# A change to a kernel

A Trainium2 kernel in raw Bass. Each change is traced through the code before it is run; then its result is given, and at the end why.

## The inputs

The reference program's inputs, by name, type and shape:

~~~text
x: float32 [1250, 1024]
src: int32 [20000]
dst: int32 [20000]
L0_gnn_ln_in_g: float32 [1024]
L0_gnn_ln_in_b: float32 [1024]
L0_gnn_W1: float32 [1024, 512]
L0_gnn_b1: float32 [512]
L0_gnn_W2: float32 [512, 256]
L0_gnn_b2: float32 [256]
L0_gnn_layer_Wa: float32 [3, 256, 256]
L0_gnn_layer_ba: float32 [3, 256]
L0_gnn_layer_Wb: float32 [3, 256, 256]
L0_gnn_layer_bb: float32 [3, 256]
L0_gnn_layer_ng: float32 [3, 256]
L0_gnn_layer_nb: float32 [3, 256]
L0_gnn_Wd1: float32 [256, 512]
L0_gnn_bd1: float32 [512]
L0_gnn_Wd2: float32 [512, 1024]
L0_gnn_bd2: float32 [1024]
L0_gnn_out_g: float32 [1024]
L0_gnn_out_b: float32 [1024]
L1_gnn_W_self0: float32 [1024, 1024]
L1_gnn_W_neigh0: float32 [1024, 1024]
L1_gnn_b0: float32 [1024]
L1_gnn_W_self1: float32 [1024, 1024]
L1_gnn_W_neigh1: float32 [1024, 1024]
L1_gnn_b1: float32 [1024]
~~~

## The kernel

This version passes the check below. Parts that the changes do not touch are left out, as marked.

~~~python
import concourse.bass as bass
from concourse import mybir
ALU = mybir.AluOpType
ACT = mybir.ActivationFunctionType
AX = mybir.AxisListType
F32 = mybir.dt.float32
F32R = mybir.dt.float32r
BF16 = mybir.dt.bfloat16
F16 = mybir.dt.float16
I32 = mybir.dt.int32
N, E = 1250, 20000
D, H, B, LAYERS = 1024, 512, 256, 3
NT = 125
T = N // NT
# ... lines 15 to 17 left out
KD, KH, KB = D // 128, H // 128, B // 128
CH = 418
NCH = -(-N // CH)
NW = CH * NCH
EPS = 1e-5
HALVES = ((0, 0), (0, 1), (1, 0))
def raw(ap):
    return ap.bitcast(F32)
class Map:
    def __init__(self, nc, start):
        self.nc, self.at = nc, start
    def __call__(self, name, shape, dt):
        size = 2 if dt in (BF16, F16) else 4
        for n in shape[1:]:
            size *= n
        t = self.nc.alloc_sbuf_tensor_at(name, list(shape), dt, offset=self.at)
        self.at += -(-size // 32) * 32
        return t
def newton_rstd(dve, done, count, rstd, var_eps, root, scratch):
    dve.reciprocal(rstd, root).then_inc(done, 1)
    dve.wait_ge(done, count + 1)
    dve.tensor_tensor(scratch, rstd, rstd, ALU.mult).then_inc(done, 1)
    dve.wait_ge(done, count + 2)
    dve.tensor_tensor(scratch, scratch, var_eps, ALU.mult).then_inc(done, 1)
    dve.wait_ge(done, count + 3)
    dve.tensor_scalar(scratch, scratch, -0.5, 1.5, ALU.mult, ALU.add).then_inc(done, 1)
    dve.wait_ge(done, count + 4)
    dve.tensor_tensor(rstd, rstd, scratch, ALU.mult).then_inc(done, 1)
    dve.wait_ge(done, count + 5)
def carry_waits(eng, carried):
    eng.sem_inc(carried, 1)
def norm_stats(dve, step, count, stats, mean_var, var_eps, var_ready, halves, carried):
    for h, half in enumerate(halves):
        dve.bn_stats(stats[:, h, :], half).then_inc(step, 1)
    dve.wait_ge(step, count + len(halves))
    carry_waits(dve, carried)
    dve.bn_aggr(mean_var, stats).then_inc(step, 1)
    dve.wait_ge(step, count + len(halves) + 1)
    dve.tensor_scalar(var_eps, mean_var[:, 1:2], EPS, None, ALU.add).then_inc(var_ready, 1)
def norm_shift(dve, shift, mean_var, rstd, norm_ready):
    dve.scalar_tensor_tensor(out=shift, in0=mean_var[:, 0:1], scalar=-1.0, in1=rstd,
                             op0=ALU.mult, op1=ALU.mult).then_inc(norm_ready, 1)
def graph_block(nc, block, sem, io, s):
# ... lines 61 to 68 left out
    var_ready, root_ready, norm_ready, dve_step = (sem("var_ready"), sem("root_ready"),
        sem("norm_ready"), sem("dve_step"))
# ... lines 71 to 77 left out
    at = Map(nc, s.wide_at)
# ... lines 79 to 86 left out
    at = Map(nc, hot_at)
# ... lines 88 to 90 left out
    at = Map(nc, s.stage_at)
# ... lines 92 to 100 left out
    var_eps, root, rstd, shift = [[at(f"{n}{u}", [128, 1], F32) for u in range(2)]
                                  for n in ("var_eps", "root", "rstd", "shift")]
    scratch = at("scratch", [128, 1], F32)
# ... lines 104 to 109 left out
    w_f32 = nc.alloc_sbuf_tensor_at("w_first", [128, 1024], F32, offset=s.turned_at + 1024)
# ... lines 111 to 118 left out
    def _(sp):
# ... lines 120 to 122 left out
        for to, name in ((iota[0:EC, :], "iota"), (s.ident[:, :], "ident"), (s.ln_gb[:, :, :], "ln_gb")):
# ... lines 124 to 126 left out
        for n in range(2):
            if n:
                sp.wait_ge(w_ready, n)
            sp.dma_start(w_f32[:, :], io["w_units"][n, :, :]).then_inc(w_in, 16)
        def send_turned(i, u):
# ... lines 132 to 135 left out
            sp.dma_start(raw(s.at_[0:NT, :, bass.ds(t * NT, NT)]), at_stage[u][0:NT, :, :]).then_inc(at_placed[u], 16)
        def send_eye(i, u):
            t = 2 * i + u
            sp.wait_ge(at_placed[u], 16 * i + 32)
            carry_waits(sp, s.carried)
# ... lines 141 to 154 left out
    def _(act):
        xt_view = [p[:, 0:4 * NT].rearrange("p (k n) -> p k n", k=4) for p in ps_x]
        at_view = [p[0:NT, 0:4 * NT].rearrange("p (k n) -> p k n", k=4) for p in ps_a]
        def take_root(t, u):
            act.wait_ge(var_ready, t + 1)
            act.activation(root[u][0:NT, :], var_eps[u][0:NT, :], ACT.Sqrt).then_inc(root_ready, 1)
        def norm_tile(i, u, last):
            t = 2 * i + u
            act.wait_ge(norm_ready, t + 1)
            act.wait_ge(x_in[u], 16 * i + 16)
            act.wait_ge(xhat_read, t + 1)
            act.activation(xhat[0:NT, :], x_rows[u][0:NT, :], ACT.Identity, bias=shift[u][0:NT, :],
                           scale=rstd[u][0:NT, :]).then_inc(xhat_ready, 1)
# ... lines 168 to 170 left out
        def read_counts(i, u):
            t = 2 * i + u
            act.wait_ge(counts_done, t + 1)
            for b, (c0, c1) in enumerate(COLS):
                act.activation(counts[u][0:NT, c0:c1], ps_counts[b][0:NT, 0:c1 - c0], ACT.Identity,
                               accum_out=deg_part[0:NT, b, bass.ds(t, 1)]).then_inc(counts_out, 1)
        def affine(i, u):
# ... lines 178 to 180 left out
            for k in range(KD):
                act.activation(xt_f32[:, k, :], xt_view[k // 4][:, k % 4, :], ACT.Identity,
                               bias=s.ln_gb[:, 1, k:k + 1], scale=s.ln_gb[:, 0, k:k + 1]).then_inc(xt_affine, 1)
# ... lines 184 to 192 left out
        for u in range(2):
            act.sem_inc(at_stored[u], 16)
            act.sem_inc(at_placed[u], 16)
# ... lines 196 to 204 left out
        def tile(i, u, load, ahead):
            t = 2 * i + u
            read_counts(i, u)
            norm_tile(i + u, 1 - u, not load)
            if ahead:
                take_root(t + 2, u)
            affine(i, u)
            stage_turned(i + u - 1, 1 - u)
# ... lines 213 to 224 left out
    def _(pool):
        pool.memset(zeros[0:EC, :], 0.0).then_inc(zeroed, 1)
        pool.memset(raw(s.at_[:, :, N:NW]), 0.0).then_inc(zeroed, 1)
        for hl in range(2):
            pool.memset(raw(s.xn[:, hl, :, N:NW]), 0.0).then_inc(zeroed, 1)
        for n in range(2):
            pool.wait_ge(w_in, 16 * (n + 1))
            pool.tensor_copy(s.wring[:, n, 0, :], w_f32[:, :]).then_inc(w_hi, 1)
# ... lines 233 to 235 left out
        def split(t):
            cols = bass.ds(t * NT, NT)
            pool.wait_ge(xt_affine, KD * (t + 2))
            pool.tensor_copy(s.xn[:, 0, :, cols], xt_f32[:, :, :]).then_inc(xt_hi, 1)
# ... lines 240 to 242 left out
        def add_eye(i, u):
# ... lines 244 to 246 left out
            pool.tensor_tensor(eye_block[u][0:NT, :], at_stage[u][0:NT, bass.ds(t, 1), :].rearrange("p a n -> p (a n)"),
                               s.ident[0:NT, 0:NT], ALU.add).then_inc(at_eye, 1)
        pool.sem_inc(xt_split, 1)
        for u in range(2):
            pool.sem_inc(eye_placed[u], 16)
        pool.sem_inc(at_eye, 2)
# ... lines 253 to 262 left out
    def _(dve):
# ... lines 264 to 268 left out
        def normalizer(t, u):
            dve.wait_ge(var_ready, t + 1)
            dve.wait_ge(root_ready, t + 1)
# ... lines 272 to 274 left out
        def hot(t):
            first, last, before = load_range(dve, t)
            with dve.Fori(first, last) as q:
                step = q + before
                slot = dve.snap(step & (RING - 1))
                dve.wait_ge(hot_free, step)
# ... lines 281 to 306 left out
        up, down, last, first, width, before = [row[0:1, j * T:(j + 1) * T] for j in range(6)]
# ... lines 308 to 310 left out
        dve.tensor_scalar(first, down, -1.0, float(Q), ALU.mult, ALU.add).then_inc(rng_step, 1)
# ... lines 312 to 315 left out
        dve.tensor_tensor(width, last, first, ALU.subtract).then_inc(rng_step, 1)
# ... lines 317 to 319 left out
        for t in range(1, T):
            dve.tensor_tensor(before[:, t:t + 1], before[:, t - 1:t], width[:, t - 1:t], ALU.add).then_inc(rng_step, 1)
            n += 1
            dve.wait_ge(rng_step, n)
        dve.tensor_copy(ranges_i[0:1, 0:T], first).then_inc(ranges, 1)
        dve.tensor_copy(ranges_i[0:1, T:2 * T], last).then_inc(ranges, 1)
        dve.scalar_tensor_tensor(out=ranges_i[0:1, 2 * T:3 * T], in0=before, scalar=float(Q), in1=first,
                                 op0=ALU.add, op1=ALU.subtract).then_inc(ranges, 1)
# ... lines 328 to 340 left out
        dve.tensor_tensor(s.deg[0:NT, :], deg_part[0:NT, 0, :], deg_part[0:NT, 1, :], ALU.add).then_inc(deg_step, 1)
        dve.wait_ge(deg_step, 1)
        dve.tensor_tensor(s.deg[0:NT, :], s.deg[0:NT, :], deg_part[0:NT, 2, :], ALU.add).then_inc(deg_step, 1)
# ... lines 344 to 346 left out
        dve.reciprocal(s.deg_inv[0:NT, :], s.deg[0:NT, :]).then_inc(deg_step, 1)
    @block.tensor
    def _(pe):
# ... lines 350 to 355 left out
        pe.sem_inc(hot_free, Q + RING - 1)
        pe.sem_inc(hot_ready, Q - 1)
        pe.sem_inc(xhat_read, 1)
        pe.sem_inc(xt_affine, KD)
        pe.sem_inc(at_out, 3)
# ... lines 361 to 363 left out
        def count(t):
            first, last, before = load_range(pe, t)
# ... lines 366 to 368 left out
            with pe.Fori(first, last) as q:
                step = q + before
                slot = pe.snap(step & (RING - 1))
                pe.wait_ge(hot_ready, step)
# ... lines 373 to 382 left out
        def turn_norm(t):
            pe.wait_ge(xhat_ready, t + 1)
            pe.wait_ge(xt_affine, KD * (t + 1))
# ... lines 386 to 410 left out
def encoder_block(nc, block, sem, io, s):
# ... lines 412 to 421 left out
    at = Map(nc, s.stage_at)
    w_f32 = at("w_f32", [128, 1024], F32)
# ... lines 424 to 432 left out
    at = Map(nc, s.xn_at)
# ... lines 434 to 449 left out
    GROUPS = ((0, EARLY), (EARLY, T))
# ... lines 451 to 461 left out
    def _(sp):
        sp.dma_start(s.biases[:, :], io["biases"]).then_inc(vec_in, 16)
        for i in range(LAYERS):
            sp.dma_start(bb_row[0:NT, i, :], io["bb"][i:i + 1, :].to_broadcast([NT, B])).then_inc(vec_in, 16)
        for n in range(2, UNITS):
            if n >= 3:
                sp.wait_ge(w_ready, n)
            sp.dma_start(w_f32[:, :], io["w_units"][n, :, :]).then_inc(w_in, 16)
# ... lines 470 to 474 left out
        sp.dma_start(w_f32[:, :], io["Wd2"][2 * 128:3 * 128, :]).then_inc(wd_in[2], 16)
# ... lines 476 to 478 left out
    def _(pool):
        def halves(n, slot):
            pool.wait_ge(w_in, 16 * (n + 1))
            carry_waits(pool, s.carried)
            pool.tensor_copy(s.wring[:, slot, 0, :], w_f32[:, :]).then_inc(w_hi, 1)
# ... lines 484 to 486 left out
        def layer(i, last):
# ... lines 488 to 494 left out
        pool.sem_inc(w_in, 32)
        pool.sem_inc(w_hi, 2)
        pool.sem_inc(w_ready, 2)
        pool.sem_inc(h_added, 2)
# ... lines 499 to 502 left out
        for k in range(KH):
            hi, lo = [s.w_self[:, h, k * D:(k + 1) * D] for h in range(2)]
            pool.wait_ge(wd_hi, k + 1)
            pool.tensor_tensor(lo, wd_f32[k % 3][:, :], raw(hi), ALU.subtract).then_inc(wd_ready, 1)
    @block.scalar
    def _(act):
        def relu(n, j, bias):
            act.wait_ge(z_mm, n + 1)
            act.wait_ge(z_split, n + 1)
            carry_waits(act, s.carried)
            act.activation(act_out[j % 2][:, :], ps_z[j % 2][:, 0:CH], ACT.Relu,
                           bias=s.biases[:, bass.ds(bias, 1)]).then_inc(z_out, 1)
# ... lines 515 to 520 left out
        def turned(i, t):
            act.wait_ge(t_mm, T * i + t + 1)
            act.wait_ge(h_added, T * i + t + 1)
            carry_waits(act, s.carried)
            for k in range(KB):
                act.activation(z_new[t % 2][:, k, :], ps_t[t % 2][:, k * NT:(k + 1) * NT], ACT.Relu,
                               bias=s.biases[:, bass.ds(NB + KB * i + k, 1)],
                               scale=s.biases[:, bass.ds(NG + KB * i + k, 1)]).then_inc(t_out, 1)
        def roots(i, group):
            lo, hi = GROUPS[group]
            act.wait_ge(b_var, 2 * i + group + 1)
            act.activation(b_rt[0:NT, lo:hi], b_ve[0:NT, lo:hi], ACT.Sqrt).then_inc(b_root, 1)
# ... lines 533 to 540 left out
        def wd2_high(k):
            hi = s.w_self[:, 0, k * D:(k + 1) * D]
            act.wait_ge(wd_in[k % 3], 16 * (k // 3 + 1))
            act.activation(hi, wd_f32[k % 3][:, :], ACT.Copy).then_inc(wd_hi, 1)
        def layer(i, last):
# ... lines 546 to 565 left out
        for j in range(ZC):
            act.wait_ge(z_mm, KH * NCH + j + 1)
            k, cols = chunk(j)
            act.activation(h_f32[:, k, cols], ps_z[j % 2][:, 0:CH], ACT.Identity,
                           bias=s.biases[:, B2 + k:B2 + k + 1]).then_inc(z_out, 1)
# ... lines 571 to 578 left out
    def _(dve):
        def split(n, dst_hi, dst_lo, src):
            dve.wait_ge(z_out, n + 1)
            dve.tensor_copy(dst_hi, src).then_inc(z_hi, 1)
            dve.wait_ge(z_hi, n + 1)
            dve.tensor_tensor(dst_lo, src, raw(dst_hi), ALU.subtract).then_inc(z_split, 1)
        def g_low(i, t):
            dve.wait_ge(g_hi, T * i + t + 1)
            dve.tensor_tensor(gn[0:NT, 1, t, :], ps_g[t % 4][0:NT, 0:B], raw(gn[0:NT, 0, t, :]),
                              ALU.subtract).then_inc(g_lo, 1)
        def h_low(i, t):
            dve.wait_ge(h_hi, T * i + t + 1)
            dve.tensor_tensor(ht[:, 1, :, nodes(t)], h_f32[:, :, nodes(t)], raw(ht[:, 0, :, nodes(t)]),
                              ALU.subtract).then_inc(h_ready, 1)
# ... lines 593 to 599 left out
        def variances(i, group):
            lo, hi = GROUPS[group]
            dve.wait_ge(b_stats, T * i + hi)
            carry_waits(dve, s.carried)
            for t in range(lo, hi):
                dve.bn_aggr(b_mv[0:NT, t, :], b_st[0:NT, t, :]).then_inc(b_step, 1)
            dve.wait_ge(b_step, (T + 10) * i + hi + 5 * group)
            dve.tensor_scalar(b_ve[0:NT, lo:hi], b_mv[0:NT, lo:hi, 1], EPS, None, ALU.add).then_inc(b_var, 1)
        def normalize(i, group):
            lo, hi = GROUPS[group]
            dve.wait_ge(b_var, 2 * i + group + 1)
            dve.wait_ge(b_root, 2 * i + group + 1)
            newton_rstd(dve, b_step, (T + 10) * i + hi + 5 * group, b_rs[0:NT, lo:hi], b_ve[0:NT, lo:hi],
                        b_rt[0:NT, lo:hi], b_scr[0:NT, lo:hi])
            for t in range(lo, hi):
                dve.tensor_scalar(zb[0:NT, t, :], zb[0:NT, t, :], b_mv[0:NT, t, 0:1], b_rs[0:NT, t:t + 1],
                                  ALU.subtract, ALU.mult).then_inc(b_norm, 1)
        def layer(i, last):
            for j in range(ZC):
                k, cols = chunk(j)
# ... lines 620 to 647 left out
        def split_wide(j):
            k, c = j % KH, j // KH
            hi, lo = [s.wide[:, hl, k, c * CH:(c + 1) * CH] for hl in range(2)]
            split(ZD + j, hi, lo, act_out[j % 2][:, :])
        dve.sem_inc(z_split, 2)
        dve.wait_ge(vec_in, 16 * (1 + LAYERS))
        for landed, count in s.turned_landed:
            dve.wait_ge(landed, count)
        with dve.Fori(0, KH // 2) as i:
            for j in range(2 * NCH):
                cols = bass.ds((j % NCH) * CH, CH)
                hi, lo = [s.wide[:, hl, bass.ds(2 * i + j // NCH, 1), cols] for hl in range(2)]
                hi, lo = [x.rearrange("p a n -> p (a n)") for x in (hi, lo)]
                split(2 * NCH * i + j, hi, lo, act_out[j % 2][:, :])
        for j in range(ZC):
            k, cols = chunk(j)
# ... lines 664 to 670 left out
    def _(pe):
# ... lines 672 to 689 left out
        def with_counts(i, j):
            m, cols = chunk(j)
# ... lines 692 to 707 left out
        def turn(i, lo, hi):
            for t in range(lo, hi):
# ... lines 710 to 716 left out
        def last_dense(c):
            wd1 = s.wring[:, SLOT[UNIT_WD1], :, :].rearrange("p h (k m) -> p h k m", k=KB)
            cols = slice(c * CH, (c + 1) * CH)
            pe.wait_ge(h_ready, T * (LAYERS - 1) + min(T, -(-(c + 1) * CH // NT)))
            for m in range(KH):
                j = KH * c + m
                pe.wait_ge(z_split, ZD + j + 1)
                mm = dense(ps_z[j % 2][:, 0:CH], lambda h, k: wd1[:, h, k, m * 128:(m + 1) * 128],
                           lambda h, k: ht[:, h, k, cols], KB)
                mm.then_inc(z_mm, 1)
        def layer(i, last):
# ... lines 728 to 744 left out
            pe.sem_inc(w_free, 1)
        with pe.Fori(0, KH // 2) as i:
            for u in range(2):
                w = s.wring[:, u, :, :].rearrange("p h (k m) -> p h k m", k=KD)
                pe.wait_ge(w_ready, 2 * i + u + 1)
                for c in range(NCH):
                    j = u * NCH + c
                    cols = slice(c * CH, (c + 1) * CH)
                    pe.wait_ge(z_split, 2 * NCH * i + j + 1)
                    mm = dense(ps_z[j % 2][:, 0:CH], lambda h, k: w[:, h, k, :], lambda h, k: s.xn[:, h, k, cols], KD)
                    mm.then_inc(z_mm, 1)
                pe.wait_ge(z_mm, 2 * NCH * i + (u + 1) * NCH)
                pe.sem_inc(w_free, 1)
# ... lines 758 to 761 left out
        for j in range(ZC):
            m, cols = chunk(j)
            if j >= 2:
                pe.wait_ge(z_out, done + j - 1)
            mm = dense(ps_z[j % 2][:, 0:CH], lambda h, k: w2[:, h, k, m * 128:(m + 1) * 128],
                       lambda h, k: s.wide[:, h, k, cols], KH)
            mm.then_inc(z_mm, 1)
        pe.wait_ge(z_mm, done + ZC)
        pe.sem_inc(w_free, 1)
        pe.wait_ge(w_ready, UNIT_WA + 1)
        for t in range(T):
            pe.wait_ge(z_split, done + 2 + KB * (((t + 1) * NT - 1) // CH + 1))
            if t >= 4:
                pe.wait_ge(g_lo, t - 3)
            g_tile(t, weights(SLOT[UNIT_WA], 0))
        pe.wait_ge(g_mm, T)
        pe.sem_inc(w_free, 1)
        for landed, count in s.turned_landed:
            pe.wait_ge(landed, count)
# ... lines 781 to 794 stand in the diff
    gain_row, bias_row = at("gain_row", [128, D], F32), at("bias_row", [128, D], F32)
    bd_f32 = at("bd_f32", [128, D], F32)
# ... lines 797 to 808 stand in the diff
        for u in range(2):
            sp.dma_start(xr[u][0:NT, :], io["x"][u * NT:(u + 1) * NT, :]).then_inc(x_in[u], 16)
        sp.dma_start(gain_row[0:NT, :], io["out_g"].to_broadcast([NT, D])).then_inc(row_in, 16)
# ... lines 812 to 818 stand in the diff
                t = 2 * i + u
                sp.wait_ge(xo_ready, t + 1)
# ... lines 821 to 941 stand in the diff
            for c in range(2):
                out = banks[2 * (t % 2) + c][0:NT, :]
                for h in range(2):
                    pe.matmul(out, ones[0:1, 0:NT], bd[0:1, h, 512 * c:512 * c + 512], start=(h == 0), stop=False)
                for k in range(KH):
                    for p, (a, b) in enumerate(HALVES):
                        mm = pe.matmul(out, s.wide[:, a, k, t * NT:(t + 1) * NT],
                                       s.w_self[:, b, k * D + 512 * c:k * D + 512 * c + 512],
# ... lines 950 to 957 stand in the diff
    a_in = [sem("a_in0"), sem("a_in1")]
    o_mm, o_biased, o_resid, o_done, o_relu = (sem("o_mm"), sem("o_biased"), sem("o_resid"),
        sem("o_done"), sem("o_relu"))
    o_out = [sem("o_out0"), sem("o_out1")]
    res_in = [sem("res_in0"), sem("res_in1")]
    w_in, w_hi, w_ready = [sem("sw_in0"), sem("sw_in1")], sem("sw_hi"), sem("sw_ready")
    f_step, f_var, f_root, f_norm, f_normed = sem("f_step"), sem("f_var"), sem("f_root"), sem("f_norm"), sem("f_normed")
    g = nc.alloc_sbuf_tensor_at("g_rows", [128, 2, T, 512], F32R, offset=s.g_at)
    at = Map(nc, s.late_at)
# ... lines 967 to 975 stand in the diff
    f_mv = at("f_mv", [128, 2], F32)
    f_ve, f_rt, f_sc = [at(f"f_{n}", [128, 1], F32) for n in ("ve", "rt", "sc")]
    f_rs, f_sh = [[at(f"f_{n}{u}", [128, 1], F32) for u in range(2)] for n in ("rs", "sh")]
    assert at.at <= nc.sbuf_usable_end, at.at
    ps_t, ps_g, ps_self, ps_a = s.banks[0:2], s.banks[2:4], s.banks[4:6], s.banks[6:8]
    HF = T // 2
    PHASES = [(l, hf, agg) for l in range(2) for hf in range(2) for agg in range(2)]
    def counted(phase):
# ... lines 984 to 991 stand in the diff
                src = io["x2_dram"] if l == 0 else io["h1_dram"]
# ... lines 993 to 1000 stand in the diff
                        sp.wait_ge(turned, l * T + t + 1)
                        sp.dma_start(rows[u][0:NT, :], src[bass.ds((t + 2) * NT, NT), :]).then_inc(rows_in[u], 16)
            if agg:
                with sp.Fori(0, HF) as i:
                    for u in range(2):
                        t = 2 * i + u
                        sp.wait_ge(o_mm, o0 + t + 1)
                        sp.dma_start(raw(a_st[u][0:NT, :, :]),
                                     io["at_dram"][bass.ds(t, 1), :, :, :].rearrange("a p k d -> p (a k) d"))\
                          .then_inc(a_in[u], 16)
                        if l == 1:
                            sp.wait_ge(o_out[u], 16 * (T + 1) + 16 * HF * hf + 16 * i)
                            sp.dma_start(res[u][0:NT, 0, :], io["x2_dram"][bass.ds(t * NT, NT), 512 * hf:512 * hf + 512])\
                              .then_inc(res_in[u], 16)
# ... lines 1015 to 1017 left out
    def _(pool):
        for phase, (l, hf, agg) in enumerate(PHASES):
            if phase == 0:
                continue
            w = io["w_self" if agg else "w_neigh"]
            to = s.w_self if agg else s.w_neigh
            for u in range(2):
                pool.dma_start(w_f32[u][:, :], w[l, hf, u]).then_inc(w_in[u], 16)
            if phase >= 2:
                pool.wait_ge(h_used, T * (phase - 1) + 2)
            for k in range(KD):
                u = k % 2
                c = KD * (phase - 1) + k
                hi, lo = [to[:, h, k * 512:(k + 1) * 512] for h in range(2)]
                pool.wait_ge(w_in[u], 16 * (c // 2 + 1))
                pool.tensor_copy(hi, w_f32[u][:, :]).then_inc(w_hi, 1)
                pool.wait_ge(w_hi, c + 1)
                pool.tensor_tensor(lo, w_f32[u][:, :], raw(hi), ALU.subtract).then_inc(w_ready, 1)
                pool.wait_ge(w_ready, c + 1)
                if k + 2 < KD:
                    pool.dma_start(w_f32[u][:, :], w[l, hf, k + 2]).then_inc(w_in[u], 16)
    def through(eng, phase, stage, tile):
# ... lines 1040 to 1042 left out
        with eng.Fori(0, HF - 1) as i:
# ... lines 1044 to 1052 left out
    def _(act):
        def stage(phase, i, u):
            n0, g0, o0 = counted(phase)
            t = 2 * i + u
            cols = bass.ds(t * NT, NT)
            if phase % 4 == 0:
                l = phase // 4
                act.wait_ge(turned, l * T + t + 1)
                carry_waits(act, s.carried)
                for b in range(2):
                    act.activation(ht[:, 4 * b:4 * b + 4, cols],
# ... lines 1064 to 1067 left out
            carry_waits(act, s.carried)
            act.activation(st[u][:, 0, :, :], ht[:, :, cols], ACT.Copy).then_inc(st_hi, 1)
        def tile(phase, i, u):
            l, hf, agg = PHASES[phase]
            n0, g0, o0 = counted(phase)
            t = 2 * i + u
            rows_t = bass.ds(t * NT, NT)
            if not agg:
                act.wait_ge(h_used, n0 + t + 3)
                carry_waits(act, s.carried)
                act.activation(g[0:NT, 0, bass.ds(t, 1), :].rearrange("p a n -> p (a n)"), ps_g[u][0:NT, :],
                               ACT.Copy).then_inc(g_hi, 1)
            elif l == 0:
                act.wait_ge(o_done, o0 + t + 3)
                act.activation(o[u][0:NT, :], o[u][0:NT, :], ACT.Relu).then_inc(o_relu, 1)
                act.wait_ge(o_relu, o0 + t + 1)
                act.dma_start(io["h1_dram"][rows_t, 512 * hf:512 * hf + 512], o[u][0:NT, :]).then_inc(o_out[u], 16)
            elif hf == 0:
                act.wait_ge(o_done, o0 + t + 3)
                act.dma_start(io["y_dram"][rows_t, :], o[u][0:NT, :]).then_inc(o_out[u], 16)
            else:
                act.wait_ge(f_var, t + 1)
                act.activation(f_rt[0:NT, :], f_ve[0:NT, :], ACT.Sqrt).then_inc(f_root, 1)
                act.wait_ge(f_norm, t + 1)
                for h, y in enumerate((res[u][0:NT, 1, :], o[u][0:NT, :])):
                    act.activation(rows[u][0:NT, 512 * h:512 * h + 512], y, ACT.Identity, bias=f_sh[u][0:NT, :],
                                   scale=f_rs[u][0:NT, :]).then_inc(f_normed, 1)
                act.wait_ge(f_normed, 2 * t + 2)
                act.dma_start(io["out"][rows_t, :], rows[u][0:NT, :]).then_inc(o_out[u], 16)
        act.wait_ge(bias_in, 32)
        for u in range(2):
            act.sem_inc(o_out[u], 16)
        act.sem_inc(ht_ready, 1)
# ... lines 1101 to 1105 left out
    def _(dve):
        def stage(phase, i, u):
# ... lines 1108 to 1110 left out
            dve.tensor_tensor(st[u][:, 1, :, :], ht[:, :, bass.ds(t * NT, NT)], raw(st[u][:, 0, :, :]),
                              ALU.subtract).then_inc(st_ready, 1)
        def tile(phase, i, u):
            l, hf, agg = PHASES[phase]
            n0, g0, o0 = counted(phase)
            t = 2 * i + u
            if not agg:
                hi, lo = [g[0:NT, h, bass.ds(t, 1), :].rearrange("p a n -> p (a n)") for h in range(2)]
                dve.wait_ge(g_hi, g0 + t + 1)
                dve.tensor_tensor(lo, ps_g[u][0:NT, :], raw(hi), ALU.subtract).then_inc(g_lo, 1)
                return
            dve.wait_ge(h_used, n0 + t + 3)
            dve.wait_ge(o_out[u], 16 * (HF * (o0 // T) + i) + 16)
            dve.tensor_tensor(o[u][0:NT, :], ps_self[u][0:NT, :], b_rows[0:NT, l, 512 * hf:512 * hf + 512],
                              ALU.add).then_inc(o_biased, 1)
            dve.wait_ge(o_biased, o0 + t + 1)
            if l == 1:
                n = HF * hf + (1 + hf) * i + (1 + hf)
                dve.wait_ge(res_in[u], 16 * n)
                dve.tensor_tensor(o[u][0:NT, :], o[u][0:NT, :], res[u][0:NT, 0, :], ALU.add).then_inc(o_resid, 1)
                dve.wait_ge(o_resid, T * hf + t + 1)
            dve.wait_ge(o_mm, o0 + t + 3)
            dve.scalar_tensor_tensor(out=o[u][0:NT, :], in0=ps_a[u][0:NT, :], scalar=s.deg_inv[0:NT, bass.ds(t, 1)],
                                     in1=o[u][0:NT, :], op0=ALU.mult, op1=ALU.add).then_inc(o_done, 1)
            if l == 1 and hf == 1:
                dve.wait_ge(o_done, o0 + t + 3)
                norm_stats(dve, f_step, 8 * t, f_st[0:NT, :, :], f_mv[0:NT, :], f_ve[0:NT, :], f_var,
                           [res[u][0:NT, 1, :], o[u][0:NT, :]], s.carried)
                dve.wait_ge(f_var, t + 1)
                dve.wait_ge(f_root, t + 1)
                newton_rstd(dve, f_step, 8 * t + 3, f_rs[u][0:NT, :], f_ve[0:NT, :], f_rt[0:NT, :], f_sc[0:NT, :])
                norm_shift(dve, f_sh[u][0:NT, :], f_mv[0:NT, :], f_rs[u][0:NT, :], f_norm)
        dve.sem_inc(g_lo, 2)
        dve.sem_inc(o_done, 2)
        dve.wait_ge(bias_in, 32)
# ... lines 1146 to 1148 left out
    def _(pe):
        def turn(l, i, u):
            t = 2 * i + u
            pe.wait_ge(rows_in[u], 16 * (HF * l + i) + 16)
            pe.wait_ge(ht_ready, 2 * (l * T + t) + 1)
            for k in range(KD):
                mm = pe.transpose(ps_t[k // 4][:, (k % 4) * NT:(k % 4 + 1) * NT],
                                  rows[u][0:NT, k * 128:(k + 1) * 128], s.ident[0:NT, 0:NT])
            mm.then_inc(turned, 1)
        def product(out, u, w):
            for k in range(KD):
                for p, (a, b) in enumerate(HALVES):
                    mm = pe.matmul(out, st[u][:, a, k, :], w[:, b, k * 512:(k + 1) * 512],
                                   start=(k == 0 and p == 0), stop=(k == KD - 1 and p == 2))
            return mm
        def tile(phase, i, u):
            l, hf, agg = PHASES[phase]
            n0, g0, o0 = counted(phase)
            t = 2 * i + u
            pe.wait_ge(st_ready, n0 + t + 1)
            if not agg:
                pe.wait_ge(g_lo, g0 + t + 1)
                product(ps_g[u][0:NT, :], u, s.w_neigh).then_inc(h_used, 1)
                return
            pe.wait_ge(o_done, o0 + t + 1)
            product(ps_self[u][0:NT, :], u, s.w_self).then_inc(h_used, 1)
            pe.wait_ge(g_lo, g0 + 2)
            pe.wait_ge(a_in[u], 16 * (HF * (o0 // T) + i) + 16)
            for k in range(T):
                for h in range(2):
                    mm = pe.matmul(ps_a[u][0:NT, :], a_st[u][0:NT, k, :], g[0:NT, h, k, :],
                                   start=(k == 0 and h == 0), stop=(k == T - 1 and h == 1))
            mm.then_inc(o_mm, 1)
# ... lines 1182 to 1184 left out
        pe.sem_inc(h_used, 2)
        pe.sem_inc(o_mm, 2)
        for phase in range(len(PHASES)):
            if phase > 0:
                pe.wait_ge(w_ready, KD * phase)
# ... lines 1190 to 1192 left out
def places(nc):
    s = Places()
    at = Map(nc, -(-nc.sbuf_base // 32) * 32)
    s.ident = at("ident", [128, 128], F32)
    s.deg_inv = at("deg_inv", [128, T], F32)
    s.deg = at("deg", [128, T], F32)
    s.ln_gb = at("ln_gb", [128, 2, KD], F32)
    s.biases = at("biases", [128, 4 + 2 + 3 * 2 * LAYERS + 4], F32)
    s.wide_at = at.at
    s.wide = at("wide", [128, 2, KH, NW], F32R)
    s.wide_end = s.at_at = at.at
    s.at_ = at("a_turned", [128, T, NW], F32R)
    s.xn_at = at.at
    s.xn = at("x_norm", [128, 2, KD, NW], F32R)
    s.ring_at = at.at
    s.wring = at("weight_slots", [128, 2, 2, 1024], F32R)
    s.stage_at = at.at
    s.g_at = s.wide_at
# ... lines 1211 to 1217 stand in the diff
def layout(inputs):
    import numpy as np
    a = {name: np.asarray(v) for name, v in inputs.items()}
    g = {name[len("L0_gnn_"):]: v for name, v in a.items() if name.startswith("L0_gnn_")}
    def cols(v):
        return v.reshape(-1, 128).T
    def pair(first, second):
        return np.stack([first, second]).reshape(2, KB, 128, B).transpose(2, 0, 1, 3).reshape(1, 128, 1024)
    empty = np.zeros((B, B), np.float32)
    out = {
        "x": a["x"],
        "src_t": a["src"].reshape(C, EC).T,
        "dst_t": a["dst"].reshape(C, EC).T,
        "pair_weights": np.broadcast_to(np.stack([np.arange(C) // 2 + 1, Q - np.arange(C) // 2])
# ... lines 1232 to 1234 left out
        "biases": np.concatenate([cols(g["b1"]), cols(g["b2"])] + [cols(g[n]) for n in
                                 ("layer_ba", "layer_ng", "layer_nb")] + [cols(g["bd1"])], 1),
        "bb": g["layer_bb"],
        "w_units": np.concatenate([
            g["W1"].reshape(KD, 128, KH, 128).transpose(2, 1, 0, 3).reshape(KH, 128, 1024),
# ... lines 1240 to 1245 left out
        "w_self": np.stack([a["L1_gnn_W_self0"], a["L1_gnn_W_self1"]]).reshape(2, KD, 128, 2, 512).transpose(0, 3, 1, 2, 4),
        "w_neigh": np.stack([a["L1_gnn_W_neigh0"], a["L1_gnn_W_neigh1"]]).reshape(2, KD, 128, 2, 512).transpose(0, 3, 1, 2, 4),
        "sage_b": np.stack([a["L1_gnn_b0"], a["L1_gnn_b1"]]),
        "ln_gb": np.stack([cols(g["ln_in_g"]), cols(g["ln_in_b"])], 1),
    }
    return {name: np.ascontiguousarray(v) for name, v in out.items()}
def program(nc, io):
    s = places(nc)
    for stage in (graph_block, encoder_block, decoder_block, sage_block):
        with nc.Block() as block:
            stage(nc, block, nc.alloc_semaphore, io, s)
def kernel(**inputs):
# ... lines 1258 to 1262 left out
    io = {name: nc.dram_tensor(name, a.shape, mybir.dt.from_np(a.dtype), kind="ExternalInput").ap()
          for name, a in arrays.items()}
    for name, shape in (("at_dram", (T, NT, T, NT)), ("x2_dram", (N, D)), ("h1_dram", (N, D)), ("y_dram", (N, 512))):
        io[name] = nc.dram_tensor(name, shape, F32, kind="Internal").ap()
    io["out"] = nc.dram_tensor("out", (N, D), F32, kind="ExternalOutput").ap()
# ... lines 1268 to 1270 left out
~~~

## The check

Each version is built for the chip and then run in the instruction-level simulator with its race detector on. The run must end, and the outputs must be finite and agree with the reference within bounds. A version can fail by a data race, a semaphore race, a deadlock, NaN or inf, wrong values, a read of memory that it has not written, or a refusal by the build. The simulator fills memory that was never written with NaN and refuses most reads of bytes that still belong to an earlier tile. The race detector takes semaphore waits and drains, with what follows from them, as order. Queue order serves between TensorE's matmuls and transposes, except in the row-tile case below; on another engine it does not order a compute instruction's write after an earlier compute instruction's read, whatever the distance. It also counts as data races, when nothing orders them, two engines on one PSUM bank and 32-partition quadrant, reads included; two matmuls from different row tiles of one tiling mode into one bank and quadrant; and two Pool instructions in which different Q7 cores both read or both write the same 16 partitions, the cores being counted from each operand's start partition. A wait on an engine's compute instruction covers its earlier compute instructions. Most reads of SBUF or PSUM bytes last written under another tensor's name are refused, padding included.

## Change 1, to the kernel above

~~~diff
--- before.py
+++ after.py
@@ -781,14 +781,12 @@
         over_layers(pe, layer)
 def decoder_block(nc, block, sem, io, s):
     x_in = [sem("dx_in0"), sem("dx_in1")]
-    row_in, bias_split, bias_hi, ones_set = sem("row_in"), sem("bias_split"), sem("bias_hi"), sem("ones_set")
-    y_mm, y_added, xo_ready, y_scaled, y2_added = (sem("y_mm"), sem("y_added"), sem("xo_ready"),
-        sem("y_scaled"), sem("y2_added"))
-    step = [sem("dec_step1"), sem("dec_step2")]
-    var_ready = [sem("dec_var1"), sem("dec_var2")]
-    root_ready = [sem("dec_root1"), sem("dec_root2")]
-    norm_ready = [sem("dec_norm1"), sem("dec_norm2")]
-    normed = [sem("dec_normed1"), sem("dec_normed2")]
+    row_in, bias_split, bias_hi, const_set = sem("row_in"), sem("bias_split"), sem("bias_hi"), sem("const_set")
+    y_mm, y_added, xo_ready, z1_ready, z2_ready = (sem("y_mm"), sem("y_added"), sem("xo_ready"),
+        sem("z1_ready"), sem("z2_ready"))
+    mean_ready, sq_ready, root_ready, rstd_step, rstd_ready = [[sem(f"dec_{n}{j}") for j in range(2)]
+        for n in ("mean_ready", "sq_ready", "root_ready", "rstd_step", "rstd_ready")]
+    shift_ready, x2_ready = sem("shift_ready"), sem("x2_ready")
     x2_out = [sem("x2_out0"), sem("x2_out1")]
     wn_in, wn_hi, wn_ready = [sem("wn_in0"), sem("wn_in1")], sem("wn_hi"), sem("wn_ready")
     at = Map(nc, s.late_at)
@@ -797,12 +795,27 @@
     bd = at("bd", [128, 2, D], F32R)
     ones = at("ones", [128, 128], F32R)
     ones_f32 = at("ones_f32", [128, 128], F32)
-    xr, xo, y, x2 = [[at(f"{n}{u}", [128, D], F32) for u in range(2)] for n in ("dec_x", "dec_xo", "dec_y", "dec_x2")]
-    small = [[{n: at(f"dec_{n}_{j}_{u}", [128, 2, 6] if n == "st" else [128, 2 if n == "mv" else 1], F32)
-               for n in ("st", "mv", "ve", "rt", "rs", "sh", "sc")} for u in range(2)] for j in range(2)]
+    eps = at("eps", [128, 1], F32)
+    xr, xo, y, z, x2 = [[at(f"{n}{u}", [128, D], F32) for u in range(2)]
+                        for n in ("dec_x", "dec_xo", "dec_y", "dec_z", "dec_x2")]
+    squares = at("squares", [128, D], F32)
+    y_sum = [at(f"y_sum{u}", [128, 2], F32) for u in range(2)]
+    z_sum = [at(f"z_sum{u}", [128, 1], F32) for u in range(2)]
+    minus_mean, square_sum, var_eps, root, rstd, scratch = [
+        [[at(f"dec_{n}{j}{u}", [128, 1], F32) for u in range(2)] for j in range(2)]
+        for n in ("minus_mean", "square_sum", "var_eps", "root", "rstd", "scratch")]
+    shift = [at(f"dec_shift{u}", [128, 1], F32) for u in range(2)]
     w_f32 = [at(f"wn_f32_{u}", [128, 512], F32) for u in range(2)]
-    assert at.at <= nc.sbuf_usable_end
+    assert at.at <= nc.sbuf_usable_end, at.at - nc.sbuf_usable_end
     banks = s.banks
+    def by_pairs(eng, tile):
+        tile(0, 0, True)
+        tile(0, 1, False)
+        with eng.Fori(1, T // 2) as i:
+            for u in range(2):
+                tile(i, u, False)
+    def before(i, u):
+        return (i, 0) if u else (i - 1, 1)
     @block.sync
     def _(sp):
         sp.dma_start(bd_f32[0:1, :], io["bd2"]).then_inc(row_in, 16)
@@ -812,7 +825,7 @@
         sp.dma_start(bias_row[0:NT, :], io["out_b"].to_broadcast([NT, D])).then_inc(row_in, 16)
         def store(i, u):
             t = 2 * i + u
-            sp.wait_ge(normed[1], t + 3)
+            sp.wait_ge(x2_ready, t + 3)
             sp.dma_start(io["x2_dram"][bass.ds(t * NT, NT), :], x2[u][0:NT, :]).then_inc(x2_out[u], 16)
         with sp.Fori(0, T // 2 - 1) as i:
             for u in range(2):
@@ -821,121 +834,123 @@
                 sp.wait_ge(y_added, 2 * t + 2)
                 sp.dma_start(xr[u][0:NT, :], io["x"][bass.ds((t + 2) * NT, NT), :]).then_inc(x_in[u], 16)
                 store(i, u)
+        for layer in range(2):
+            sp.dma_start(s.sage_bias[0:NT, layer, :], io["sage_b"][layer:layer + 1, :].to_broadcast([NT, D]))\
+              .then_inc(s.bias_in, 16)
+        for u in range(2):
+            sp.wait_ge(x2_out[u], 48)
+            sp.dma_start(s.rows[u][0:NT, :], io["x2_dram"][u * NT:(u + 1) * NT, :]).then_inc(s.rows_in[u], 16)
         for u in range(2):
             store(T // 2 - 1, u)
-        for u in range(2):
-            sp.wait_ge(x2_out[u], 16 * (T // 2 + 1))
+        s.x2_landed = [(x2_out[u], 16 * (T // 2 + 1)) for u in range(2)]
     @block.gpsimd
     def _(pool):
-        pool.memset(ones_f32[:, :], 1.0).then_inc(ones_set, 1)
-        pool.wait_ge(ones_set, 1)
-        pool.tensor_copy(ones[:, :], ones_f32[:, :]).then_inc(ones_set, 1)
+        pool.memset(ones_f32[:, :], 1.0).then_inc(const_set, 1)
+        pool.memset(eps[:, :], EPS).then_inc(const_set, 1)
+        pool.wait_ge(const_set, 2)
+        pool.tensor_copy(ones[:, :], ones_f32[:, :]).then_inc(const_set, 1)
         for u in range(2):
             pool.dma_start(w_f32[u][:, :], io["w_neigh"][0, 0, u]).then_inc(wn_in[u], 16)
         pool.wait_ge(row_in, 48)
-        def x_plus_bias(i, u):
-            t = 2 * i + u
+        for t in range(T):
+            i, u = divmod(t, 2)
             pool.wait_ge(x_in[u], 16 * i + 16)
-            pool.wait_ge(y2_added, t + 1)
+            if t >= 2:
+                pool.wait_ge(z2_ready, t - 1)
             pool.tensor_tensor(xo[u][0:NT, :], xr[u][0:NT, :], bias_row[0:NT, :], ALU.add).then_inc(xo_ready, 1)
-        for i in range(T // 2):
-            for u in range(2):
-                x_plus_bias(i, u)
-                k = 2 * i + u
-                if k < KD:
-                    pool.wait_ge(wn_in[u], 16 * i + 16)
-                    hi, lo = [s.w_neigh[:, h, k * 512:(k + 1) * 512] for h in range(2)]
-                    pool.tensor_copy(hi, w_f32[u][:, :]).then_inc(wn_hi, 1)
-                    pool.wait_ge(wn_hi, k + 1)
-                    pool.tensor_tensor(lo, w_f32[u][:, :], raw(hi), ALU.subtract).then_inc(wn_ready, 1)
-                    if k + 2 < KD:
-                        pool.wait_ge(wn_ready, k + 1)
-                        pool.dma_start(w_f32[u][:, :], io["w_neigh"][0, 0, k + 2]).then_inc(wn_in[u], 16)
-    def pipeline(eng, tile):
-        tile(0, 0, None)
-        with eng.Fori(0, T // 2 - 1) as i:
-            tile(i, 1, (i, 0))
-            tile(i + 1, 0, (i, 1))
-        tile(T // 2 - 1, 1, (T // 2 - 1, 0))
-        tile(None, None, (T // 2 - 1, 1))
+            if t < KD:
+                pool.wait_ge(wn_in[u], 16 * i + 16)
+                hi, lo = [s.w_neigh[:, h, t * 512:(t + 1) * 512] for h in range(2)]
+                pool.tensor_copy(hi, w_f32[u][:, :]).then_inc(wn_hi, 1)
+                pool.wait_ge(wn_hi, t + 1)
+                pool.tensor_tensor(lo, w_f32[u][:, :], raw(hi), ALU.subtract).then_inc(wn_ready, 1)
+                if t + 2 < KD:
+                    pool.wait_ge(wn_ready, t + 1)
+                    pool.dma_start(w_f32[u][:, :], io["w_neigh"][0, 0, t + 2]).then_inc(wn_in[u], 16)
     @block.scalar
     def _(act):
-        def take_root(i, u, j):
-            m = small[j][u]
-            act.wait_ge(var_ready[j], 2 * i + u + 1)
-            act.activation(m["rt"][0:NT, :], m["ve"][0:NT, :], ACT.Sqrt).then_inc(root_ready[j], 1)
-        def normalize(i, u, j):
-            m = small[j][u]
-            act.wait_ge(norm_ready[j], 2 * i + u + 1)
-            if j == 1:
-                act.wait_ge(x2_out[u], 16 * i + 16)
-            act.activation((x2 if j else y)[u][0:NT, :], y[u][0:NT, :], ACT.Identity, bias=m["sh"][0:NT, :],
-                           scale=m["rs"][0:NT, :]).then_inc(normed[j], 1)
-        def tile(i, u, prev):
-            if i is not None:
-                take_root(i, u, 0)
-            if prev:
-                take_root(*prev, 1)
-            if i is not None:
-                normalize(i, u, 0)
-            if prev:
-                normalize(*prev, 1)
+        def deviations(i, u, j):
+            t = 2 * i + u
+            act.wait_ge(mean_ready[j], t + 1)
+            act.activation(squares[0:NT, :], (z if j else y)[u][0:NT, :], ACT.Square,
+                           bias=minus_mean[j][u][0:NT, :], accum_out=square_sum[j][u][0:NT, :]).then_inc(sq_ready[j], 1)
+            act.wait_ge(sq_ready[j], t + 1)
+            act.activation(root[j][u][0:NT, :], square_sum[j][u][0:NT, :], ACT.Sqrt, bias=eps[0:NT, :],
+                           scale=1.0 / D).then_inc(root_ready[j], 1)
+        def normalize(i, u):
+            act.wait_ge(shift_ready, 2 * i + u + 1)
+            act.wait_ge(x2_out[u], 16 * i + 16)
+            act.activation(x2[u][0:NT, :], z[u][0:NT, :], ACT.Identity, bias=shift[u][0:NT, :],
+                           scale=rstd[1][u][0:NT, :]).then_inc(x2_ready, 1)
+        def tile(i, u, first):
+            deviations(i, u, 0)
+            if not first:
+                normalize(*before(i, u))
+            deviations(i, u, 1)
         for u in range(2):
             act.sem_inc(x2_out[u], 16)
-        act.sem_inc(normed[1], 2)
-        pipeline(act, tile)
+        act.wait_ge(const_set, 2)
+        by_pairs(act, tile)
+        normalize(T // 2 - 1, 1)
     @block.vector
     def _(dve):
-        def norm_args(u, j):
-            return [small[j][u][n][0:NT] for n in ("st", "mv", "ve")]
-        def add_delta(i, u):
+        def rstds(i, u, j):
+            t = 2 * i + u
+            ve, rs, sc = var_eps[j][u][0:NT, :], rstd[j][u][0:NT, :], scratch[j][u][0:NT, :]
+            dve.wait_ge(sq_ready[j], t + 1)
+            dve.tensor_scalar(ve, square_sum[j][u][0:NT, :], 1.0 / D, EPS, ALU.mult, ALU.add).then_inc(rstd_step[j], 1)
+            dve.wait_ge(root_ready[j], t + 1)
+            dve.reciprocal(rs, root[j][u][0:NT, :]).then_inc(rstd_step[j], 1)
+            dve.wait_ge(rstd_step[j], 4 * t + 2)
+            dve.scalar_tensor_tensor(out=sc, in0=rs, scalar=ve, in1=rs, op0=ALU.mult, op1=ALU.mult)\
+               .then_inc(rstd_step[j], 1)
+            dve.wait_ge(rstd_step[j], 4 * t + 3)
+            dve.tensor_scalar(sc, sc, -0.5, 1.5, ALU.mult, ALU.add).then_inc(rstd_step[j], 1)
+            dve.wait_ge(rstd_step[j], 4 * t + 4)
+            dve.tensor_tensor(rs, rs, sc, ALU.mult).then_inc(rstd_ready[j], 1)
+            dve.wait_ge(rstd_ready[j], t + 1)
+        def second_rstd(i, u):
+            rstds(i, u, 1)
+            dve.tensor_tensor(shift[u][0:NT, :], minus_mean[1][u][0:NT, :], rstd[1][u][0:NT, :], ALU.mult)\
+               .then_inc(shift_ready, 1)
+        def tile(i, u, first):
             t = 2 * i + u
             dve.wait_ge(y_mm, t + 1)
             dve.wait_ge(x_in[u], 16 * i + 16)
-            dve.wait_ge(normed[1], t + 1)
             for c in range(2):
                 cols = slice(512 * c, 512 * c + 512)
-                dve.tensor_tensor(y[u][0:NT, cols], banks[2 * u + c][0:NT, :], xr[u][0:NT, cols], ALU.add)\
-                   .then_inc(y_added, 1)
+                dve.scalar_tensor_tensor(out=y[u][0:NT, cols], in0=banks[2 * u + c][0:NT, :], scalar=1.0,
+                                         in1=xr[u][0:NT, cols], op0=ALU.mult, op1=ALU.add,
+                                         accum_out=y_sum[u][0:NT, c:c + 1]).then_inc(y_added, 1)
             dve.wait_ge(y_added, 2 * t + 2)
-            norm_stats(dve, step[0], 8 * t, *norm_args(u, 0), var_ready[0],
-                       [y[u][0:NT, 512 * c:512 * c + 512] for c in range(2)], s.carried)
-        def add_x(i, u):
-            t = 2 * i + u
-            dve.wait_ge(normed[0], t + 1)
-            dve.tensor_tensor(y[u][0:NT, :], y[u][0:NT, :], gain_row[0:NT, :], ALU.mult).then_inc(y_scaled, 1)
-            dve.wait_ge(y_scaled, t + 1)
+            dve.tensor_scalar(minus_mean[0][u][0:NT, :], y_sum[u][0:NT, 0:1], y_sum[u][0:NT, 1:2], -1.0 / D,
+                              ALU.add, ALU.mult).then_inc(mean_ready[0], 1)
+            if not first:
+                second_rstd(*before(i, u))
+            dve.wait_ge(mean_ready[0], t + 1)
+            dve.wait_ge(x2_ready, t + 1)
+            dve.scalar_tensor_tensor(out=z[u][0:NT, :], in0=y[u][0:NT, :], scalar=minus_mean[0][u][0:NT, :],
+                                     in1=gain_row[0:NT, :], op0=ALU.add, op1=ALU.mult).then_inc(z1_ready, 1)
+            rstds(i, u, 0)
+            dve.wait_ge(z1_ready, t + 1)
             dve.wait_ge(xo_ready, t + 1)
-            dve.tensor_tensor(y[u][0:NT, :], y[u][0:NT, :], xo[u][0:NT, :], ALU.add).then_inc(y2_added, 1)
-            dve.wait_ge(y2_added, t + 3)
-            norm_stats(dve, step[1], 8 * t, *norm_args(u, 1), var_ready[1],
-                       [y[u][0:NT, 512 * c:512 * c + 512] for c in range(2)], s.carried)
-        def shifts(i, u, j):
-            m = small[j][u]
-            t = 2 * i + u
-            dve.wait_ge(var_ready[j], t + 1)
-            dve.wait_ge(root_ready[j], t + 1)
-            newton_rstd(dve, step[j], 8 * t + 3, m["rs"][0:NT, :], m["ve"][0:NT, :], m["rt"][0:NT, :], m["sc"][0:NT, :])
-            norm_shift(dve, m["sh"][0:NT, :], m["mv"][0:NT, :], m["rs"][0:NT, :], norm_ready[j])
-        def tile(i, u, prev):
-            if i is not None:
-                add_delta(i, u)
-            if prev:
-                add_x(*prev)
-            if i is not None:
-                shifts(i, u, 0)
-            if prev:
-                shifts(*prev, 1)
-        dve.sem_inc(y2_added, 2)
+            dve.scalar_tensor_tensor(out=z[u][0:NT, :], in0=z[u][0:NT, :], scalar=rstd[0][u][0:NT, :],
+                                     in1=xo[u][0:NT, :], op0=ALU.mult, op1=ALU.add,
+                                     accum_out=z_sum[u][0:NT, :]).then_inc(z2_ready, 1)
+            dve.wait_ge(z2_ready, t + 1)
+            dve.tensor_scalar(minus_mean[1][u][0:NT, :], z_sum[u][0:NT, :], -1.0 / D, None, ALU.mult)\
+               .then_inc(mean_ready[1], 1)
+        dve.sem_inc(x2_ready, 2)
         dve.wait_ge(row_in, 48)
         dve.tensor_copy(bd[0:1, 0, :], bd_f32[0:1, :]).then_inc(bias_hi, 1)
         dve.wait_ge(bias_hi, 1)
         dve.tensor_tensor(bd[0:1, 1, :], bd_f32[0:1, :], raw(bd[0:1, 0, :]), ALU.subtract).then_inc(bias_split, 1)
-        pipeline(dve, tile)
+        by_pairs(dve, tile)
+        second_rstd(T // 2 - 1, 1)
     @block.tensor
     def _(pe):
         pe.wait_ge(bias_split, 1)
-        pe.wait_ge(ones_set, 2)
+        pe.wait_ge(const_set, 3)
         for t in range(T):
             if t >= 2:
                 pe.wait_ge(y_added, 2 * (t - 1))
@@ -950,8 +965,7 @@
                                        start=False, stop=(k == KH - 1 and p == 2))
             mm.then_inc(y_mm, 1)
 def sage_block(nc, block, sem, io, s):
-    rows_in = [sem("rows_in0"), sem("rows_in1")]
-    bias_in = sem("bias_in")
+    rows_in, bias_in, rows, b_rows = s.rows_in, s.bias_in, s.rows, s.sage_bias
     turned, ht_ready, st_hi, st_ready, h_used = (sem("turned"), sem("ht_ready"), sem("st_hi"),
         sem("st_ready"), sem("h_used"))
     g_hi, g_lo = sem("sg_hi"), sem("sg_lo")
@@ -967,9 +981,7 @@
     ht = at("h_turned", [128, KD, N], F32)
     st = [at(f"h_stage{u}", [128, 2, KD, NT], F32R) for u in range(2)]
     a_st = [at(f"a_stage{u}", [128, T, NT], F32R) for u in range(2)]
-    rows = [at(f"h_rows{u}", [128, D], F32) for u in range(2)]
     w_f32 = [at(f"w_stage{u}", [128, 512], F32) for u in range(2)]
-    b_rows = at("sage_bias", [128, 2, D], F32)
     o = [at(f"o{u}", [128, 512], F32) for u in range(2)]
     res = [at(f"res{u}", [128, 2, 512], F32) for u in range(2)]
     f_st = at("f_st", [128, 2, 6], F32)
@@ -984,8 +996,8 @@
         return T * phase, T * ((phase + 1) // 2), T * (phase // 2)
     @block.sync
     def _(sp):
-        sp.dma_start(b_rows[0:NT, 0, :], io["sage_b"][0:1, :].to_broadcast([NT, D])).then_inc(bias_in, 16)
-        sp.dma_start(b_rows[0:NT, 1, :], io["sage_b"][1:2, :].to_broadcast([NT, D])).then_inc(bias_in, 16)
+        for landed, count in s.x2_landed:
+            sp.wait_ge(landed, count)
         for phase, (l, hf, agg) in enumerate(PHASES):
             n0, g0, o0 = counted(phase)
             if not agg and hf == 0:
@@ -993,8 +1005,8 @@
                 if l == 1:
                     for u in range(2):
                         sp.wait_ge(o_out[u], 16 * (T + 1))
-                for u in range(2):
-                    sp.dma_start(rows[u][0:NT, :], src[u * NT:(u + 1) * NT, :]).then_inc(rows_in[u], 16)
+                    for u in range(2):
+                        sp.dma_start(rows[u][0:NT, :], src[u * NT:(u + 1) * NT, :]).then_inc(rows_in[u], 16)
                 with sp.Fori(0, HF - 1) as i:
                     for u in range(2):
                         t = 2 * i + u
@@ -1211,7 +1223,11 @@
     at = Map(nc, s.wide_at + 2 * T * 512 * 4)
     s.w_self = at("w_self", [128, 2, KD * 512], F32R)
     s.w_neigh = at("w_neigh", [128, 2, KD * 512], F32R)
+    s.rows = [at(f"h_rows{u}", [128, D], F32) for u in range(2)]
+    s.sage_bias = at("sage_bias", [128, 2, D], F32)
     s.late_at = at.at
+    s.rows_in = [nc.alloc_semaphore(f"rows_in{u}") for u in range(2)]
+    s.bias_in = nc.alloc_semaphore("bias_in")
     s.carried = nc.alloc_semaphore("carried")
     s.banks = [nc.alloc_psum_tensor(f"bank{b}", [128, 512], F32) for b in range(8)]
     return s
~~~

### Trace

1. The diff, hunk by hunk.
 - Decoder semaphores: `const_set`, `z1_ready`, `z2_ready`, pairs `mean_ready`, `sq_ready`, `root_ready`, `rstd_step`, `rstd_ready`, then `shift_ready`, `x2_ready`.
 - Decoder buffers: `eps`, `z`, `squares`, sums and [128,1] statistics replace `small`; `by_pairs` and `before` are added.
 - Decoder SP: the store waits `x2_ready`; `sage_bias` and the first two `rows` loads move here; the final `x2_out` wait becomes `s.x2_landed`.
 - Pool: `eps` memset, `xo` guarded by `z2_ready`.
 - ACT: Square with `accum_out`, Sqrt with bias `eps`, one normalize.
 - DVE: fused adds with sums, Newton step, `z`.
 - PE: `const_set` 3.
 - Sage: `rows`, `b_rows`, `rows_in`, `bias_in` come from `s`; SP starts by waiting `x2_landed`.
 - `places`: 16384 bytes of `rows` and `sage_bias` go before `late_at`.

2. Arithmetic. `minus_mean[0]` is (sum0+sum1)·(-1/D). The Square gives the sum of (y-mean)², and Sqrt with `scale=1.0 / D` and bias `eps` gives the deviation. z = (y-mean)·gain·rstd + xo equals the old normalize, gain, add. x2 = z·rstd + shift with shift = -mean·rstd. The values agree.

3. Operand legality. The y add has one PSUM input (`banks`) and one SBUF input, and its scalar is 1.0, so the PSUM page's limit of one PSUM tensor input holds. All other inputs start at partition 0, so the Vector page's two-quadrant hang does not arise. `minus_mean[0]` mixes one pointer scalar and one immediate. `eps` is written by Pool over 128 partitions, and ACT waits `const_set` 2, which needs both memsets since the copy itself waits 2. Legal.

4. Does the lag by one tile deadlock? T=10. DVE tile 0 signals mean0, waits `x2_ready` 1 (2 preset), waits the Square, and signals mean1. ACT tile 0 does both deviations. DVE tile 1: mean0 of 1, then `second_rstd(0,0)` waits `sq_ready[1]` 1, already due, and signals `shift_ready` 1; ACT tile 1 does Square(1,0), normalize(0), then Square(1,1). DVE tile t waits `x2_ready` t+1 = 2 + (t-1) normalizes, that is through t-2, done in ACT tile t-1. Middle, t=5: needs 6, normalizes 0 to 3. Last: `second_rstd` for 9 after tile 9, then ACT's normalize of 9. SP loads xr t+2 before storing t, so tile t+1 always has its x. No cycle.

5. Reuse of buffers at distance two. y: the ACT reader of t-2 is covered by the `sq_ready[0]` wait, the DVE reader by `z1_ready`. z and `minus_mean[1]`: `x2_ready` t+1 follows normalize(t-2), which waited `shift_ready` and follows the Square of t-2. `rstd[1]` and `shift` are rewritten in tile t for t-1; tile t-1's `x2_ready` t covers normalize(t-3). `square_sum[0]` is rewritten by ACT after `mean_ready[0]` t+1, which DVE issues after its waits of tile t-2. `squares` has a `sq_ready` wait after every write. `rstd_step` rises 4 per tile, matching 4t+2, 4t+3, 4t+4. All close.

6. xo: Pool at t waits `z2_ready` t-1, the z2 of t-2. PSUM banks: PE waits `y_added` 2(t-1), both reads of t-2. Closed.

7. Does `sp.wait_ge(x2_out[u], 48)` prove row block u is stored? Four stores per u are issued by then, on one semaphore, and the Trainium skill's DMA page warns that in-flight DMAs sharing one can fill the count early. Store i waits `x2_ready` 2i+u+3, and that normalize waited `x2_out[u]` 16i+16, so store i-1 had landed. The stores are serial, the value at the wait is at least 64, and row blocks 0 and 1 are in DRAM. Closed.

8. Space. Decoder, from `late_at`: 12288 + 8192 + 1024 + 32 + 40960 + 4096 + 960 + 4096 = 71648 bytes, less than sage's 82752. Sage's own end is unchanged, because the 16384 bytes removed from it sit just before it. Fits.

9. The last x2 stores. The old block ended with `sp.wait_ge(x2_out[u], 16 * (T // 2 + 1))`. Now the stores of t=8 and t=9 are issued last and nothing in the decoder waits for them; ACT's last wait is `x2_out[1]` 80, and `x2_out[0]` reaches 96 only after store 8. The one printed wait for 96 is in sage's SP. Which sage buffers overlie `x2`? Offsets from `late_at`: decoder `xr0` at 21536, then ten 4096-byte buffers in order xr, xo, y, z, x2, so `x2[0]` is 54304..58400 and `x2[1]` 58400..62496. Sage: `h_turned` 0..40000, `st[0]` 40000..48000, `st[1]` 48000..56000, `a_st` 56000..66048. The low half `st[1][:, 1]` is 52000..56000 and overlaps `x2[0]` in 54304..56000.

10. Is the DVE write of that half gated by SP? For t=1 DVE writes `st[u][:, 1, :, :]` after ACT's `st_hi`. ACT's copy follows `turned` 2. PE's turns of t=0 and 1 wait `rows_in[0]` 16 and `rows_in[1]` 16, plus `ht_ready`, which ACT supplies. Those loads are now issued in the decoder, ahead of stores 8 and 9. Before the change they were issued by sage SP, after the stores had landed. So the sage chain rows_in → PE → ACT → DVE passes without SP's `x2_landed` wait. `bias_in` is also decoder-issued.

11. Could rows landing imply the store's end? No: the rows loads precede the stores on SP, and the DMA page names the completion semaphore as the ordering a kernel author has. Does the block's end cover it? The code's own `turned_landed`, waited for by DVE and PE in the encoder, shows that outstanding DMAs are carried over a block boundary. The builder's exit lines are not printed; the Trainium skill does not say that a block end waits for DMAs. The hidden stage lines are unchanged and cannot name `x2_out`, a semaphore sage never received except through `x2_landed`.

12. Other places: `a_st` also overlies x2, but its DMAs come from SP after the wait. Rows of t+2 from `x2_dram` follow SP's wait too. The reload for l=1 remains after both `o_out` waits. `h_turned` overlies only xr, xo and earlier buffers, whose transfers were waited on.

13. Forecast: the statistics pipeline closes; the fault is the store of tile 8 reading `x2[0]` while sage's DVE writes the low half of `st[1]` for tile 1, with no order between them. A happens-before detector should report a data race, whatever the timing. The remaining doubt is whether the block's end waits for DMAs.

Verdict before the run: it fails with a data race (chance of passing: 14 in 100).

### Result

The version failed with a data race.

~~~text
RaceCondition: Single-core race (core 0)
WRITE(h_stage1_4917) without proper synchronization with prior op READ(dec_x20_4125) that updates x2_out0 to 96, but this WRITE only waited on x2_out0 >= 80. The prior op is SDMA packets on HWDGE queue of SP (qSPDynamicHW) engines 0,1,2,3,4 (#81 on engine 0).
Prior Instruction I-4233 :  SP DMACopy wait:S[x2_ready]>=11 out=[dt.float32@x2_dram_set+1024000:[[1024, 125], [1, 1024]]] in=[dt.float32@dec_x20_4125_set:[[1024, 125], [1, 1024]]] queue=qSPDynamicHW mode=Copy oob_is_err=True cce_op=AluOpType.bypass single_packet=False ant_dge_precooked=True  update:S[x2_out0]+=16
Current Instruction I-6220 : DVE TensorTensor out=[dt.float32r@h_stage1_4917_set+1000:[[2000, 128], [1, 1000]]] in=[dt.float32@h_turned_4915_set:R[DVE_tmp_6227][[10000, 128], [1250, 8], [1, 125]], dt.float32@h_stage1_4917_set:[[2000, 128], [1, 1000]]] op=AluOpType.subtract  update:S[st_ready]++1
~~~

## Trying a fix

Steps 9 to 11 found this fault: `dec_x20` is `x2[0]`, `h_stage1` is `st[1]`, the +1000 is its low half, and `x2_out0` 96 against 80 is the store of tile 8. DVE, the only ungated writer over `x2`, can wait `s.x2_landed` itself.

~~~diff
--- before.py
+++ after.py
@@ -1153,4 +1153,6 @@
                 newton_rstd(dve, f_step, 8 * t + 3, f_rs[u][0:NT, :], f_ve[0:NT, :], f_rt[0:NT, :], f_sc[0:NT, :])
                 norm_shift(dve, f_sh[u][0:NT, :], f_mv[0:NT, :], f_rs[u][0:NT, :], f_norm)
+        for landed, count in s.x2_landed:
+            dve.wait_ge(landed, count)
         dve.sem_inc(g_lo, 2)
         dve.sem_inc(o_done, 2)
~~~

DVE now waits `x2_out` 96 on both semaphores before any sage write, so both last stores have read `x2`. Both are issued in the decoder and need nothing from sage, so no deadlock arises. ACT's `ht` and high halves end at 52000, below `x2[0]` at 54304; `a_st` is loaded after SP's wait. The two waits precede a `sem_inc`, so they crowd no compute instruction. The risk left is a second race, perhaps around the early `rows` loads, hidden by the first. Chance of passing: 87 in 100.

The patched version passed the check.

The runs confirm that the store of tile 8, unordered against DVE's write in sage, was the fault, and that the two waits cure it; the wait on `x2_out[1]` is not needed for it, because no DVE write in sage meets `x2[1]`; the patched version was not run on a chip. What is given up is overlap: DVE's first sage work and its `g_lo` presets now follow both stores, though the low half of `st[1]` meets `x2[0]` alone. The same waits on PE before its first `turn` would order it too; no run tested that.

## Why change 1 failed

The deciding rule is in the Trainium skill's DMA page: a DMA's data is known to have been moved only when its full completion count has arrived, and a wait for less does not order anything after that DMA. Before the change the decoder's SP waited for that count ahead of sage's first `rows` loads, so the chain through PE and ACT to DVE inherited it. On a chip sage's values could be stored as x2.

The trace in hindsight. Steps 9 and 10 decided it: they named the pair of accesses, and a recount gives the same offsets and the same 71648 and 82752.

Step 12 is false in "`h_turned` overlies only xr, xo and earlier buffers": `y[0]` is 37920..42016, so `h_turned`, 0..40000, covers its first 2080 bytes too. No transfer uses `y`, so the verdict stands.

The doubt of steps 11 and 13, whether the block's end waits for DMAs, rested on unprinted builder behaviour. The failing run settles it for this detector: the end did not order the store. The patched version showed no second fault.

To carry over. When a block's final DMA wait is handed to one engine of the next block, check that every access that writes over the DMA's source, or reads or writes its destination, is still ordered after the full count, by its own wait or through a chain of waits. Issuing loads earlier can cut such a chain.
